# A change to a kernel

A Trainium2 kernel in raw Bass. Each change is traced through the code before it is run; then its result is given, and at the end why.

## The inputs

From the reference program:

~~~python
kernel_name = 'mk_gnn_resnorm_d4_gnn_r64_f66bf6'
~~~

The reference program's inputs, by name, type and shape:

~~~text
x: float32 [100000, 64]
src: int32 [25000]
dst: int32 [25000]
edge_attr_3: float32 [25000, 3]
L0_gnn_Wd1: float32 [3, 64]
L0_gnn_bd1: float32 [64]
L0_gnn_g1: float32 [64]
L0_gnn_b1: float32 [64]
L0_gnn_Wd2: float32 [64, 64]
L0_gnn_bd2: float32 [64]
L0_gnn_g2: float32 [64]
L0_gnn_b2: float32 [64]
L0_gnn_W1: float32 [64, 64]
L0_gnn_W2: float32 [64, 64]
L0_gnn_W3: float32 [64, 64]
L1_gnn_W_l: float32 [64, 64]
L1_gnn_W_r: float32 [64, 64]
L1_gnn_b: float32 [64]
L1_gnn_gamma: float32 [64]
L1_gnn_beta: float32 [64]
L2_gnn_W: float32 [1, 128]
L2_gnn_b: float32 [1]
L3_gnn_W1: float32 [128, 64]
L3_gnn_b1: float32 [128]
L3_gnn_W2: float32 [128, 128]
L3_gnn_b2: float32 [128]
L3_gnn_W3: float32 [64, 128]
L3_gnn_b3: float32 [64]
~~~

## The kernel

This version passes the check below. Parts that the changes do not touch are left out, as marked.

~~~python
import math
import concourse.bass as bass
from concourse import mybir
from contextlib import ExitStack
F32 = mybir.dt.float32
I32 = mybir.dt.int32
BF16 = mybir.dt.bfloat16
ALU = mybir.AluOpType
ACT = mybir.ActivationFunctionType
AX = mybir.AxisListType.X
N = 100000
E = 25000
C = 64
H = 128
P = 128
CT = 4
CE = CT * P
ITERS = -(-E // (2 * CE))
EP = ITERS * 2 * CE
NT = EP // P
ST = 10
NODE_ROWS = 8
DN = P * NODE_ROWS
D_FULL = N // DN
# ... lines 25 to 29 left out
GELU = "gelu_and_others"
LN_EXP = "natural_log_exp_and_others"
# ... lines 32 to 34 left out
    def sb(self, name, shape, dt=F32):
        return self.ctx.enter_context(self.nc.sbuf_tensor(name, shape, dt))
    def dram(self, name, shape, dt=F32):
        return self.nc.dram_tensor(name, shape, dt, kind="Internal").ap()
class Stage:
# ... lines 40 to 45 left out
    def sb(self, name, shape, dt=F32):
        return self.ctx.enter_context(self.nc.sbuf_tensor(f"{self.name}_{name}", shape, dt))
    def ps(self, name, shape, dt=F32):
        return self.ctx.enter_context(self.nc.psum_tensor(f"{self.name}_{name}", shape, dt))
    def sem(self, name):
        s = self.nc.alloc_semaphore(f"{self.name}_{name}")
        self.sems.append(s)
        return s
    def pair(self, name):
        return [self.sem(f"{name}0"), self.sem(f"{name}1")]
# ... lines 56 to 61 left out
def groups(ap, n):
    return ap.rearrange("p (n f) -> p n f", n=n)
def over(ap, f):
    return ap.unsqueeze(2).to_broadcast([ap.shape[0], ap.shape[1], f])
def row(ap, n):
    return ap.rearrange("(a n) -> a n", a=1)
def build(nc, a, out):
    ctx = ExitStack()
    with ctx:
        k = Plan(nc, ctx)
        k.ident = k.sb("ident", [P, P])
        k.ones = k.sb("ones", [P, H])
        k.same = k.sb("same", [P, EP], BF16)
# ... lines 75 to 82 left out
        k.rcount = k.sb("rcount", [P, NT])
        k.ones3 = k.sb("ones3", [3, P], BF16)
        k.parts = k.sb("parts", [9, 2 * H + C], BF16)
        k.eps = k.sb("eps", [P, 4])
        k.minus = k.sb("minus", [P, P])
        k.center = k.sb("center", [P, P])
# ... lines 89 to 95 stand in the diff
        k.wcat = k.sb("wcat", [P, C])
        k.wbn = k.sb("wbn", [P, C])
        k.wbn_r = k.sb("wbn_r", [P, P])
        k.bnrow = k.sb("bnrow", [1, 3, C])
        k.shift = k.sb("shift", [1, NODE_ROWS, C])
        k.w_att_s = k.sb("w_att_s", [P, C])
# ... lines 102 to 112 left out
        k.mlp = k.dram("mlp", (C, EP))
        k.x1 = k.dram("x1", (N, C))
# ... lines 115 to 137 left out
def index_stage(nc, k, a):
    Q = NT // 2
    with Stage(nc, "ix") as g:
# ... lines 141 to 151 left out
        dsteps = g.sem("dsteps"); dturned = g.sem("dturned"); dlogs = g.sem("dlogs"); roots_out = g.sem("roots_out")
        cuts = g.sem("cuts")
# ... lines 154 to 156 left out
        loaded = g.sem("loaded"); ends_in = g.sem("ends_in"); none_in = g.sem("none_in")
        consts = g.sem("consts"); wsteps = g.sem("wsteps"); esteps = g.sem("esteps"); turned = g.sem("turned")
        tables = g.sem("tables"); win_in = g.pair("win_in"); win_used = g.pair("win_used")
        filled = g.sem("filled"); zeros = g.sem("zeros"); made = g.sem("made")
        dstp = a["dstp"]
        with nc.Block() as block:
            n_loads = []
            @block.sync
            def _(sp):
                def load(dst, src):
                    sp.dma_start(dst, src).then_inc(loaded, 16)
                    n_loads.append(1)
# ... lines 169 to 171 left out
                for h in range(2):
                    rows = slice(C * h, C * h + C)
                    load(k.w_logit[0:C, rows], a["L0_gnn_W2"])
                    load(k.w_logit[C:P, rows], a["L0_gnn_W1"])
                    for n, name in enumerate(("g1", "b1", "g2", "b2")):
                        load(k.col[rows, n:n + 1], a["L0_gnn_" + name].rearrange("(n a) -> n a", a=1))
                    load(k.w1[rows, :], a["W1T"])
# ... lines 179 to 187 stand in the diff
                for n, name in enumerate(("b", "gamma", "beta")):
                    load(k.bnrow[:, n, :], row(a["L1_gnn_" + name], C))
                load(k.w_att_s[:, :], a["L2_gnn_W"][:, 0:C].to_broadcast([P, C]))
                load(k.w_att_d[:, :], a["L2_gnn_W"][:, C:P].to_broadcast([P, C]))
                load(k.b_att[:, :], row(a["L2_gnn_b"], 1).to_broadcast([P, 1]))
                load(k.col[:, 4:5], a["L3_gnn_b1"].rearrange("(n a) -> n a", a=1))
# ... lines 194 to 196 left out
                load(k.b1row[:, :], row(a["L3_gnn_b1"], H).to_broadcast([P, H]))
                for at, name, n in ((0, "b1", H), (H, "b2", H), (2 * H, "b3", C)):
                    load(bfull[:, at:at + n], row(a["L3_gnn_" + name], n).to_broadcast([9, n]))
                load(k.b3[:, :], row(a["L3_gnn_b3"], C).to_broadcast([P, C]))
                sp.wait_ge(none_in, 1)
                sp.dma_start(k.where.rearrange("(q n) a -> q (n a)", q=80), none[:, :]).then_inc(filled, 16)
                with sp.Fori(0, ITERS) as j:
                    for b in range(2):
                        sp.wait_ge(win_used[b], j)
                        sp.dma_start(win[b][:, :], row(dstp[bass.ds((2 * j + b) * CE, CE + 1)], CE + 1)
                                     .to_broadcast([P, CE + 1])).then_inc(win_in[b], 16)
                sp.wait_ge(dsteps, 8)
                for n in range(9):
                    sp.dma_start(row(k.roots[n, :], EP).rearrange("a (q e) -> (a q) e", e=2 * P), rcut[n // 3][:, :])\
# ... lines 211 to 215 left out
            def _(pool):
                gp = nc.gpsimd
                gp.memset(none[:, :], NONE).then_inc(none_in, 1)
                gp.memset(k.wd2[:, :], 0.0).then_inc(zeros, 1)
                gp.memset(k.ident[:, :], 0.0)
# ... lines 221 to 225 left out
                gp.memset(k.eps[:, 3:4], 1.0).then_inc(consts, 1)
# ... lines 227 to 230 left out
            def _(pe):
# ... lines 232 to 237 left out
                i.then_inc(turned, 1)
# ... lines 239 to 243 left out
                nc.tensor.matmul(pc[:, :], crow[:, 2, 0:Q], k.ones[0:1, 0:1], start=True, stop=True).then_inc(dturned, 1)
# ... lines 245 to 263 left out
            def _(dve):
# ... lines 265 to 276 left out
                dve.wait_ge(turned, 1)
# ... lines 278 to 347 left out
def reuse(eng, sem, value):
    if not (isinstance(value, int) and value == 0):
        eng.wait_ge(sem, value)
def last_of(j, b):
    return 2 * j + (b + 1)
def mlp_and_gram_stage(nc, k, a):
    with Stage(nc, "mg") as g:
# ... lines 355 to 361 stand in the diff
        zs = [g.sb(f"zs{b}", [P, CT]) for b in range(2)]
        q = g.sb("q", [P, NT])
        act = [g.sb(f"act{b}", [P, CE // 2]) for b in range(2)]
        pz = [g.ps(f"pz{b}", [P, CT * C]) for b in range(2)]
# ... lines 366 to 372 stand in the diff
                e[n, layer] = g.sem(f"{n}{layer}")
# ... lines 374 to 380 stand in the diff
        pG = g.ps("pG", [P, P + 1])
# ... lines 382 to 402 stand in the diff
                        at = bass.ds((2 * j + b) * ST, ST)
                        pool.wait_ge(put_done[b], 16 * ST * j)
                        gp.tensor_copy(stage_i[b][:, :], k.put[:, at])
                        gp.tensor_copy(stage_v[b][:, :], edge[:, at]).then_inc(staged, 1)
                        pool.wait_ge(staged, last_of(j, b))
                        pool.sem_inc(passed, 1)
                        for t in range(ST):
                            gp.indirect_dma_start(
# ... lines 411 to 415 left out
                with pool.Fori(0, NT // (2 * ST)) as j:
                    for b in range(2):
                        at = bass.ds((2 * j + b) * ST, ST)
                        gp.tensor_copy(stage_i[b][:, :], k.src[:, at]).then_inc(staged, 1)
# ... lines 420 to 422 left out
                        for t in range(ST):
                            gp.indirect_dma_start(
                                out=stage_v[b][:, t:t + 1], out_offset=None, in_=k.where,
                                in_offset=bass.IndirectOffsetOnAxis(ap=stage_i[b][:, t:t + 1], axis=0),
                                bounds_check=bound, oob_is_err=False).then_inc(got[b], 16)
                    for b in range(2):
                        pool.wait_ge(got[b], 16 * ST * j + 16 * ST)
                        gp.tensor_copy(k.pos[:, bass.ds((2 * j + b) * ST, ST)], stage_v[b][:, :])\
# ... lines 431 to 449 stand in the diff
                            sp.wait_ge(d["cen"], 2 * q - 2)
                        sp.dma_start(X[w][b][0:p, :], node_rows(a["x"], 2 * q + b, p)).then_inc(x_in[w][b], 16)
# ... lines 452 to 458 stand in the diff
                    load(2 * j + 2, 0)
                    store(2 * j, 0)
                    load(2 * j + 3, 1)
                    store(2 * j + 1, 1)
# ... lines 463 to 468 stand in the diff
                    sp.wait_ge(x1_out[1][b], seen(pairs - 2, 1))
# ... lines 470 to 483 stand in the diff
                        i = t.matmul(pz[b][:, n * P:n * P + P], act[b][:, n * P:n * P + P], k.wd2[:, :],
                                     start=False, stop=n == CT // 2 - 1, skip_group_check=True)
# ... lines 486 to 531 stand in the diff
                    act_.wait_ge(e["sumsq", layer], 2 * ITERS)
                    s.activation(q[:, :], q[:, :], ACT.Ln, scale=1.0 / C, bias=k.eps[:, 0:1]).then_inc(var_ln, 1)
                    act_.wait_ge(var_ln, layer)
                    s.activation(q[:, :], q[:, :], ACT.Exp, scale=-0.5).then_inc(dev, 1)
# ... lines 536 to 563 stand in the diff
                        reuse(act_, d["sumsq"], 2 * q)
                        s.activation(Q[b][0:p, :], Y[w][b][0:p, :], ACT.Square).then_inc(d["sq"], 1)
                    for b, p in enumerate(sizes(q)):
                        act_.wait_ge(d["sumsq"], last_of(q, b))
                        s.activation(st[b][0:p, 1, :], st[b][0:p, 1, :], ACT.Ln, scale=1.0 / C,
                                     bias=k.eps[0:p, 0:1]).then_inc(d["ln"], 1)
# ... lines 570 to 581 stand in the diff
                def center_edges(j, layer):
                    for b in range(2):
                        dve.wait_ge(e["prod", layer], last_of(j, b))
                        v.tensor_reduce(out=zs[b][:, :], in_=groups(pz[b][:, :], CT), op=ALU.add, axis=AX)\
                            .then_inc(e["sum", layer], 1)
                    for b in range(2):
                        dve.wait_ge(e["sum", layer], last_of(j, b))
                        v.scalar_tensor_tensor(groups(z[:, bass.ds((2 * j + b) * CT * C, CT * C)], CT),
                                               over(zs[b][:, :], C), -1.0 / C, groups(pz[b][:, :], CT),
                                               ALU.mult, ALU.add).then_inc(e["cen", layer], 1)
                def sum_edges(j, layer):
                    for b in range(2):
                        dve.wait_ge(e["sq", layer], last_of(j, b))
                        dve.sem_inc(passed_dve, 1)
                        v.tensor_reduce(out=q[:, bass.ds((2 * j + b) * CT, CT)], in_=groups(zq[b][:, :], CT),
# ... lines 597 to 617 stand in the diff
                        dve.wait_ge(x_in[w][b], seen(q, w))
                        v.tensor_reduce(out=st[b][0:p, 0, :], in_=groups(X[w][b][0:p, :], NODE_ROWS),
                                        op=ALU.add, axis=AX).then_inc(d["sum"], 1)
                    for b, p in first:
                        dve.wait_ge(d["sum"], last_of(q, b))
                        v.scalar_tensor_tensor(groups(Y[w][b][0:p, :], NODE_ROWS), over(st[b][0:p, 0, :], C),
                                               -1.0 / C, groups(X[w][b][0:p, :], NODE_ROWS), ALU.mult, ALU.add)\
                            .then_inc(d["cen"], 1)
                    for b, p in second:
                        dve.wait_ge(d["dev"], last_of(r, b))
# ... lines 628 to 646 stand in the diff
                dve.wait_ge(dev, 4)
                v.tensor_tensor(k.gram[0:C, 0:C], pG[0:C, 0:C], lower[:, 0:C], ALU.add)
                v.tensor_tensor(k.gram[0:C, P:P + 1], pG[0:C, P:P + 1], lower[:, C:C + 1], ALU.add)
def node_rows(ap, chunk, parts):
    v = ap[bass.ds(chunk * DN, parts * NODE_ROWS)]
    return v.rearrange("(p n) f -> p (n f)", n=NODE_ROWS)
def attention_stage(nc, k, a):
    with Stage(nc, "at") as g:
        pairs = lambda name, shape, dt=F32: [g.sb(f"{name}{b}", shape, dt) for b in range(2)]
        both = lambda name, shape, dt=F32: [pairs(f"{name}{w}", shape, dt) for w in range(2)]
# ... lines 657 to 664 left out
        S = pairs("S", [P, CE])
        Y = both("Y", [P, 2 * CT * C])
        N1 = pairs("N1", [P, 2 * CT * C])
        Q = pairs("Q", [P, 2 * CT * C])
        Z = pairs("Z", [P, CT * C])
# ... lines 670 to 672 left out
        st = pairs("st", [P, 3, 2 * CT])
# ... lines 674 to 678 left out
        pG = g.ps("pG", [P, P + 1])
        got = [g.pair(f"got{w}_") for w in range(2)]; mlp_in = [g.pair(f"mlp_in{w}_") for w in range(2)]
        s1_out = g.pair("s1_out"); d1_out = g.pair("d1_out")
        e = {n: g.sem(n) for n in ("staged", "passed", "zeros", "starts", "turned", "ends", "anew", "products", "logits", "values",
# ... lines 683 to 695 left out
        with nc.Block() as block:
            @block.gpsimd
            def _(pool):
                gp = nc.gpsimd
                for w in range(2):
                    for b in range(2):
                        gp.memset(W[w][b][:, :], 0.0).then_inc(e["zeros"], 1)
                bound = pool.to_reg(N - 1)
                pool.wait_ge(e["zeros"], 4)
                def gather(q, w):
                    for b in range(2):
                        at = bass.ds((2 * q + b) * CT, CT)
                        if not isinstance(q, int) or q >= 2:
                            pool.wait_ge(e["turned"], 2 * q - 2)
                            pool.wait_ge(e["cen"], 2 * q - 2)
                        gp.tensor_copy(idx[w][b][:, 0:CT], k.src[:, at])
                        gp.tensor_copy(idx[w][b][:, CT:2 * CT], k.dst[:, at]).then_inc(e["staged"], 1)
# ... lines 713 to 729 left out
            def _(sp):
                def load(q, w):
                    for b in range(2):
                        if not isinstance(q, int) or q >= 2:
                            sp.wait_ge(e["weighed"], 2 * q - 2)
                        for h in (low, high):
                            sp.dma_start(V[w][b][h, :], k.mlp[:, bass.ds((2 * q + b) * CE, CE)])\
                                .then_inc(mlp_in[w][b], 16)
                def step(q, r, w):
                    if q is not None:
                        if not isinstance(q, int):
                            load(q + 1, 1 - w)
                        for b in range(2):
                            sp.wait_ge(e["norm"], last_of(q, b))
                            sp.dma_start(one(by_chunk(k.s1), 2 * q + b), ends(N1[b])[:, :, 0, :]).then_inc(s1_out[b], 16)
                    if r is not None:
                        for b in range(2):
                            sp.wait_ge(e["znorm"], last_of(r, b))
                            sp.dma_start(one(by_chunk(k.d1), 2 * r + b), groups(Z[b][:, :], CT)).then_inc(d1_out[b], 16)
# ... lines 749 to 762 left out
            def _(pe):
                t = nc.tensor
                def step(q, r, w):
                    if q is not None:
                        for b in range(2):
# ... lines 768 to 772 left out
                            i.then_inc(e["turned"], 1)
# ... lines 774 to 778 left out
                    if r is not None:
# ... lines 780 to 784 left out
                        for b in range(2):
                            pe.wait_ge(e["masked"], last_of(r, b))
                            for n in range(CT // 2):
                                m = em[b][:, n * P:n * P + P]
                                first = isinstance(r, int) and r == 0 and b == 0 and n == 0
                                end = isinstance(r, int) and r == ITERS - 1 and b == 1 and n == CT // 2 - 1
                                t.matmul(pG[:, 0:P], m, m, start=first, stop=end, skip_group_check=True)
                                i = t.matmul(pG[:, P:P + 1], m, k.ones[:, 0:1], start=False, stop=end,
                                             skip_group_check=True)
# ... lines 794 to 802 left out
            def _(act):
                s = nc.scalar
                s.preload_act_table_set(LN_EXP)
                def step(q, r, w):
                    first = [] if q is None else range(2)
                    second = [] if r is None else range(2)
                    for b in first:
                        act.wait_ge(e["turned"], last_of(q, b))
# ... lines 811 to 815 left out
                    for b in first:
                        act.wait_ge(e["cen"], last_of(q, b))
                        reuse(act, e["sumsq"], 2 * q)
                        s.activation(Q[b][:, :], Y[w][b][:, :], ACT.Square).then_inc(e["sq"], 1)
                    for b in first:
                        act.wait_ge(e["sumsq"], last_of(q, b))
                        s.activation(st[b][:, 1, :], st[b][:, 1, :], ACT.Ln, scale=1.0 / C, bias=k.eps[:, 0:1])\
                            .then_inc(e["ln"], 1)
                    for b in first:
                        act.wait_ge(e["ln"], last_of(q, b))
                        s.activation(st[b][:, 2, :], st[b][:, 1, :], ACT.Exp, scale=-0.5).then_inc(e["dev"], 1)
# ... lines 827 to 833 left out
                    for b in second:
                        act.wait_ge(e["zcen"], last_of(r, b))
                        reuse(act, e["zsumsq"], 2 * r)
                        s.activation(R[b][:, :], Z[b][:, :], ACT.Square).then_inc(e["zsq"], 1)
# ... lines 838 to 851 left out
            def _(dve):
# ... lines 853 to 857 left out
                def step(q, r, w):
# ... lines 859 to 873 left out
                    for b in first:
                        dve.wait_ge(e["sum"], last_of(q, b))
                        v.scalar_tensor_tensor(groups(Y[w][b][:, :], 2 * CT), over(st[b][:, 0, :], C), -1.0 / C,
                                               groups(W[w][b][:, :], 2 * CT), ALU.mult, ALU.add).then_inc(e["cen"], 1)
# ... lines 878 to 882 left out
                    for b in first:
                        dve.wait_ge(e["sq"], last_of(q, b))
                        v.tensor_reduce(out=st[b][:, 1, :], in_=groups(Q[b][:, :], 2 * CT), op=ALU.add, axis=AX)\
                            .then_inc(e["sumsq"], 1)
# ... lines 887 to 912 left out
                    for b in second:
                        dve.wait_ge(e["zsum"], last_of(r, b))
                        v.scalar_tensor_tensor(groups(Z[b][:, :], CT), over(zt[b][:, 0, :], C), -1.0 / C,
                                               groups(Z[b][:, :], CT), ALU.mult, ALU.add).then_inc(e["zcen"], 1)
# ... lines 917 to 927 left out
                    for b in first:
                        dve.wait_ge(e["dev"], last_of(q, b))
                        reuse(dve, s1_out[b], 16 * q)
                        v.tensor_tensor(groups(N1[b][:, :], 2 * CT), groups(Y[w][b][:, :], 2 * CT),
                                        over(st[b][:, 2, :], C), ALU.mult).then_inc(e["norm"], 1)
# ... lines 933 to 979 left out
def override_rows(nc, pool, k, table, width, idx, landing, sems, trips, bound):
    gp = nc.gpsimd
    with pool.Fori(0, trips) as j:
        for b in range(2):
            pool.wait_ge(sems["copied"][b], 16 * j)
            gp.tensor_copy(idx[b][:, :], k.pos[:, bass.ds((2 * j + b) * CT, CT)]).then_inc(sems["staged"], 1)
# ... lines 986 to 995 left out
def mean_stage(nc, k):
    with Stage(nc, "me") as g:
        pairs = lambda name, shape, dt=F32: [g.sb(f"{name}{b}", shape, dt) for b in range(2)]
        both = lambda name, shape, dt=F32: [pairs(f"{name}{w}", shape, dt) for w in range(2)]
        W = both("W", [P, CT * C])
        X = both("X", [P, CE])
        S = pairs("S", [C, CE])
# ... lines 1003 to 1005 left out
        pG = g.ps("pG", [P, P + 1])
# ... lines 1007 to 1010 left out
        with nc.Block() as block:
# ... lines 1012 to 1080 left out
            def _(dve):
# ... lines 1082 to 1088 left out
                def step(q, w):
                    for b in range(2):
                        at = bass.ds((2 * q + b) * CE, CE)
# ... lines 1092 to 1113 left out
def batch_norm_stage(nc, k):
    with Stage(nc, "bn") as g:
# ... lines 1116 to 1119 left out
        prod = g.sem("prod"); steps = g.sem("steps"); ln = g.sem("ln"); fold = g.sem("fold")
# ... lines 1121 to 1178 left out
def update_stage(nc, k):
    Q2 = NT // 2
    G = 2 * CT
    with Stage(nc, "up") as g:
        pairs = lambda name, shape, dt=F32: [g.sb(f"{name}{b}", shape, dt) for b in range(2)]
        both = lambda name, shape, dt=F32: [pairs(f"{name}{w}", shape, dt) for w in range(2)]
# ... lines 1185 to 1194 left out
        st = pairs("st", [P, 5, G])
        sc = pairs("sc", [P, CT])
        dot = g.sb("dot", [P, NT])
        more = g.sb("more", [Q2, 2 * P]); cum = g.sb("cum", [Q2, 2 * P])
# ... lines 1199 to 1210 left out
        with nc.Block() as block:
            @block.sync
            def _(sp):
                def load(q, w, used=True):
                    for b in range(2):
                        i = 2 * q + b
                        if used:
                            sp.wait_ge(e["mixed"], 2 * q + (b - 3))
                        sp.dma_start(ends(X[w][b])[:, :, 0, :], one(by_chunk(k.d1), i)).then_inc(x_in[w][b], 16)
                        sp.dma_start(ends(X[w][b])[:, :, 1, :], one(by_chunk(k.agg), i)).then_inc(x_in[w][b], 16)
                        sp.dma_start(groups(R[w][b][:, :], CT), one(by_chunk(k.s1), i)).then_inc(x_in[w][b], 16)
# ... lines 1222 to 1242 left out
            def _(pe):
                t = nc.tensor
                def turn(q, w, b):
                    pe.wait_ge(x_in[w][b], ring_uses(q, w, 48))
                    reuse(pe, e["flat"], 2 * q)
                    for n in range(CT):
                        t.transpose(pX[b][:, n * P:n * P + P], X[w][b][:, n * P:n * P + P], k.ident[:, :])
                    for n in range(CT // 2):
                        i = t.transpose(pX[b][:, (CT + n) * P:(CT + n) * P + P], R[w][b][:, n * P:n * P + P],
                                        k.ident[:, :])
                    i.then_inc(e["turned"], 1)
# ... lines 1254 to 1274 left out
                def mix(r, w, b):
# ... lines 1276 to 1281 left out
                    t.matmul(pY[b][:, CT * C:], k.ident[:, :], R[w][b][:, :], start=False, stop=True,
                             skip_group_check=True).then_inc(e["mixed"], 1)
# ... lines 1284 to 1312 left out
            def _(act):
# ... lines 1314 to 1338 left out
                def dev(r, b):
# ... lines 1340 to 1374 left out
            def _(dve):
# ... lines 1376 to 1391 left out
                def norm(r, b):
# ... lines 1393 to 1458 left out
def attention2_stage(nc, k):
# ... lines 1460 to 1462 left out
    with Stage(nc, "a2") as g:
        ring = lambda name, shape, dt=F32: [g.sb(f"{name}{w}", shape, dt) for w in range(2)]
        rows = g.sb("rows", [P, NT * C])
# ... lines 1466 to 1470 left out
        S = [g.sb(f"S{b}", [C, CE]) for b in range(2)]
# ... lines 1472 to 1474 left out
        st = g.sb("st", [P, 2, G])
        more, ahead, behind, cumf, cumb, pre_f, pre_b, zero, lg, mf, mb, top, ex, sf, sb_, al = (
            g.sb(n, [Q2, 2 * P]) for n in ("more", "ahead", "behind", "cumf", "cumb", "pre_f", "pre_b", "zero",
                                           "lg", "mf", "mb", "top", "ex", "sf", "sb", "al"))
# ... lines 1479 to 1492 left out
        with nc.Block() as block:
# ... lines 1494 to 1510 left out
                def load(q, w, used=True):
                    if used:
                        sp.wait_ge(e["back"], q - 1)
                    sp.dma_start(groups(D[w][:, :], G), one(by_pair(k.d2), q)).then_inc(own_in[w], 16)
# ... lines 1515 to 1532 left out
            def _(pe):
# ... lines 1534 to 1555 left out
                def turn(q, w):
                    pe.wait_ge(e["scaled"], q + 1)
                    for b in range(2):
                        if not isinstance(q, int) or q >= 1:
                            pe.wait_ge(e["summed"], 2 * q + (b - 1))
                        for n in range(CT):
                            m = (b * CT + n) * C
                            i = t.matmul(pA[b][0:C, n * P:n * P + P], WS[w][:, m:m + C], k.ident[:, :],
                                         start=True, stop=True)
                        i.then_inc(e["turned"], 1)
# ... lines 1566 to 1728 left out
def gcn1_stage(nc, k):
    with Stage(nc, "g1") as g:
        pairs = lambda name, shape, dt=F32: [g.sb(f"{name}{b}", shape, dt) for b in range(2)]
        both = lambda name, shape, dt=F32: [pairs(f"{name}{w}", shape, dt) for w in range(2)]
# ... lines 1733 to 1743 left out
        with nc.Block() as block:
# ... lines 1745 to 1751 left out
                def load(q, w, used=True):
                    for b in range(2):
                        i = 2 * q + b
                        if used:
                            sp.wait_ge(e["turned"], 2 * q + (b - 3))
                        sp.dma_start(ends(W[w][b])[:, :, 0, :], one(by_chunk(k.s3), i)).then_inc(landed[w][b], 16)
                        sp.dma_start(ends(W[w][b])[:, :, 1, :], one(by_chunk(k.d3), i)).then_inc(own_in[w][b], 16)
# ... lines 1759 to 1835 left out
            def _(dve):
# ... lines 1837 to 1839 left out
                def step(q, w):
                    for b in range(2):
                        at = bass.ds((2 * q + b) * CE, CE)
# ... lines 1843 to 1854 left out
def gcn2_stage(nc, k):
    with Stage(nc, "g2") as g:
        pairs = lambda name, shape, dt=F32: [g.sb(f"{name}{b}", shape, dt) for b in range(2)]
        both = lambda name, shape, dt=F32: [pairs(f"{name}{w}", shape, dt) for w in range(2)]
# ... lines 1859 to 1863 left out
        S = pairs("S", [P, CE])
        HS = pairs("HS", [P, CE])
        HD = pairs("HD", [P, CE])
        Z = pairs("Z", [P, 2 * CT * C])
# ... lines 1868 to 1873 left out
        with nc.Block() as block:
# ... lines 1875 to 1980 left out
            def _(dve):
# ... lines 1982 to 1984 left out
                def step(q, w):
                    for b in range(2):
                        at = bass.ds((2 * q + b) * CE, CE)
# ... lines 1988 to 1999 left out
def output_stage(nc, k, out):
    with Stage(nc, "ou") as g:
        pairs = lambda name, shape, dt=F32: [g.sb(f"{name}{b}", shape, dt) for b in range(2)]
        both = lambda name, shape, dt=F32: [pairs(f"{name}{w}", shape, dt) for w in range(2)]
# ... lines 2004 to 2010 left out
        st = pairs("st", [P, 5, CT])
# ... lines 2012 to 2018 left out
        with nc.Block() as block:
# ... lines 2020 to 2045 left out
                def load(q, w, used=True):
                    for b in range(2):
                        i = 2 * q + b
                        if used:
                            sp.wait_ge(e["turned"], 2 * q + (b - 3))
                        sp.dma_start(ends(W[w][b])[:, :, 0, :], one(by_chunk(k.s5), i)).then_inc(landed[w][b], 16)
                        sp.dma_start(ends(W[w][b])[:, :, 1, :], one(by_chunk(k.d5), i)).then_inc(own_in[w][b], 16)
                    for b in range(2):
                        i = 2 * q + b
                        if used:
                            sp.wait_ge(e["totals"], 2 * q + (b - 3))
                        sp.dma_start(rr[w][b][:, :], k.roots[:, bass.ds(i * CE, CE)]).then_inc(own_in[w][b], 16)
                        if used:
                            sp.wait_ge(e["mixed"], 2 * q + (b - 3))
                        sp.dma_start(groups(X3[w][b][:, :], CT), one(by_chunk(k.x3), i)).then_inc(own_in[w][b], 16)
# ... lines 2061 to 2116 left out
            def _(dve):
# ... lines 2118 to 2123 left out
                def step(q, w):
                    for b in range(2):
                        at = bass.ds((2 * q + b) * CE, CE)
# ... lines 2127 to 2168 left out
def dense_stage(nc, k, out):
    with Stage(nc, "de") as g:
        pairs = lambda name, shape, dt=F32: [g.sb(f"{name}{b}", shape, dt) for b in range(2)]
# ... lines 2172 to 2183 left out
        st = pairs("st", [P, 9, G])
# ... lines 2185 to 2206 left out
        with nc.Block() as block:
            @block.sync
            def _(sp):
                def load(q, w):
                    for b in range(2):
                        if not isinstance(q, int) or q >= 2:
                            sp.wait_ge(e["added"], 2 * q - 2)
                        p = sizes(q)[b]
                        sp.dma_start(X[w][b][0:p, :], node_rows(k.x1, 2 * q + b, p)).then_inc(x_in[w][b], 16)
# ... lines 2216 to 2237 left out
            def _(pe):
                t = nc.tensor
                def step(q, r, s, w):
# ... lines 2241 to 2258 left out
                    if r is not None:
# ... lines 2260 to 2266 left out
                        for b in range(2):
                            pe.wait_ge(e["flat3"], last_of(r, b))
                            reuse(pe, e["less"], 2 * r)
                            for h in range(2):
                                rows = slice(h * C, h * C + C)
# ... lines 2272 to 2370 left out
            def _(pool):
                gp = nc.gpsimd
# ... lines 2373 to 2403 left out
                        v.tensor_reduce(out=st[b][p, 0, :], in_=g8(Q, b, p), op=ALU.add, axis=AX).then_inc(e["sumsq"], 1)
# ... lines 2405 to 2471 left out
~~~

## The check

Each version is built for the chip and then run in the instruction-level simulator with its race detector on. The run must end, and the outputs must be finite and agree with the reference within bounds. A version can fail by a data race, a semaphore race, a deadlock, NaN or inf, wrong values, a read of memory that it has not written, or a refusal by the build. The simulator fills memory that was never written with NaN and refuses most reads of bytes that still belong to an earlier tile.

## Change 1, to the kernel above

~~~diff
--- before.py
+++ after.py
@@ -89,7 +89,7 @@
         k.halves = k.sb("halves", [P, 2])
         k.w_logit = k.sb("w_logit", [P, P])
         k.w_value = k.sb("w_value", [P, P])
-        k.wd1 = k.sb("wd1", [4, C])
+        k.wd1 = k.sb("wd1", [100, C])
         k.wd2 = k.sb("wd2", [P, P])
         k.bd2 = k.sb("bd2", [1, CT, C])
         k.col = k.sb("col", [P, 8])
@@ -179,9 +179,9 @@
                     load(k.col[rows, 6:7], a["L3_gnn_b3"].rearrange("(n a) -> n a", a=1))
                     load(k.wd2[rows, rows], a["L0_gnn_Wd2"])
                 load(k.w_value[0:C, C:P], a["L0_gnn_W3"])
-                load(k.wd1[0:3, :], a["L0_gnn_Wd1"])
-                load(k.wd1[3:4, :], row(a["L0_gnn_bd1"], C))
                 for n in range(CT):
+                    load(k.wd1[32 * n:32 * n + 3, :], a["L0_gnn_Wd1"])
+                    load(k.wd1[32 * n + 3:32 * n + 4, :], row(a["L0_gnn_bd1"], C))
                     load(k.bd2[:, n, :], row(a["L0_gnn_bd2"], C))
                 load(k.wcat[0:C, :], a["L1_gnn_W_r"])
                 load(k.wcat[C:P, :], a["L1_gnn_W_l"])
@@ -355,7 +355,7 @@
         edge = g.sb("edge", [P, NT], I32)
         stage_i = [g.sb(f"stage_i{b}", [P, ST], I32) for b in range(2)]
         stage_v = [g.sb(f"stage_v{b}", [P, ST], I32) for b in range(2)]
-        attr = [g.sb(f"attr{b}", [4, CE]) for b in range(2)]
+        attr = g.sb("attr", [P, 2 * ITERS * P])
         z = g.sb("z", [P, NT * C], F32)
         zn = [g.sb(f"zn{b}", [P, CT * C]) for b in range(2)]
         zq = [g.sb(f"zq{b}", [P, CT * C]) for b in range(2)]
@@ -366,7 +366,7 @@
         pt = [g.ps(f"pt{b}", [P, CE // 2]) for b in range(2)]
         pos_sems = g.pair("put_done"), g.pair("got"), g.sem("staged"), g.sem("passed"), g.sem("copied")
         ones_in = g.sem("ones_in"); passed_dve = g.sem("passed_dve")
-        attr_in = g.pair("attr_in"); mlp_out = g.pair("mlp_out")
+        attr_in = g.sem("attr_in"); mlp_out = g.pair("mlp_out")
         e = {}
         for layer in (1, 2):
             for n in ("prod", "sum", "cen", "sq", "sumsq", "scaled", "turned", "gelu"):
@@ -374,7 +374,7 @@
         var_ln = g.sem("var_ln"); dev = g.sem("dev")
         X = [[g.sb(f"x{w}{b}", [P, NODE_ROWS * C]) for b in range(2)] for w in range(2)]
         Y = [[g.sb(f"y{w}{b}", [P, NODE_ROWS * C]) for b in range(2)] for w in range(2)]
-        Z = [[g.sb(f"z{w}{b}", [P, NODE_ROWS * C]) for b in range(2)] for w in range(2)]
+        Z = [[g.sb(f"z{w}{b}", [P, NODE_ROWS // 2 * (P + 1)]) for b in range(2)] for w in range(2)]
         Q = [g.sb(f"sq{b}", [P, NODE_ROWS * C]) for b in range(2)]
         st = [g.sb(f"st{b}", [P, 3, NODE_ROWS]) for b in range(2)]
         lower = g.sb("lower", [C, C + 1])
@@ -382,21 +382,22 @@
         x_in = [g.pair(f"x_in{w}_") for w in range(2)]; x1_out = [g.pair(f"x1_out{w}_") for w in range(2)]
         d = {n: g.sem("d_" + n) for n in ("sum", "cen", "sq", "sumsq", "ln", "dev", "norm", "gram")}
         pairs = D_FULL // 2 + 1
-        assert D_FULL % 2 == 1 and pairs % 2 == 1
+        ones_z = g.sem("ones_z")
+        assert D_FULL % 2 == 1 and pairs % 2 == 1 and pairs // 2 + 1 == ITERS
         def sizes(q):
             return (P, D_REST) if isinstance(q, int) and q == pairs - 1 else (P, P)
         def seen(q, w):
             return 8 * q + (8 if w else 16)
+        def twos(tile, p):
+            return groups(tile[0:p, :], NODE_ROWS // 2)[:, :, 0:P]
         with nc.Block() as block:
             @block.gpsimd
             def _(pool):
                 put_done, got, staged, passed, copied = pos_sems
                 gp = nc.gpsimd
-                for b in range(2):
-                    gp.memset(attr[b][:, :], 1.0).then_inc(ones_in, 1)
-                pool.wait_ge(ones_in, 2)
                 gp.iota(edge[:, :], pattern=[[P, NT]], base=0, channel_multiplier=1).then_inc(copied, 1)
                 pool.wait_ge(copied, 1)
+                pool.wait_ge(attr_in, 16 * CT)
                 bound = pool.to_reg(N - 1)
                 with pool.Fori(0, NT // (2 * ST)) as j:
                     for b in range(2):
@@ -431,19 +432,6 @@
                             .then_inc(copied, 1)
             @block.sync
             def _(sp):
-                sp.wait_ge(ones_in, 2)
-                with sp.Fori(0, ITERS) as j:
-                    for b in range(2):
-                        sp.wait_ge(e["prod", 1], 2 * j)
-                        sp.dma_start(attr[b][0:3, :], a["attrT"][:, bass.ds((2 * j + b) * CE, CE)])\
-                            .then_inc(attr_in[b], 16)
-                with sp.Fori(0, ITERS) as j:
-                    for b in range(2):
-                        sp.wait_ge(e["gelu", 2], last_of(j, b))
-                        rows = k.mlp[:, bass.ds((2 * j + b) * CE, CE)].rearrange("c (n h e) -> c n h e", h=2, e=P)
-                        for h in range(2):
-                            sp.dma_start(rows[:, :, h, :], groups(act[b][C * h:C * h + C, :], CT // 2))\
-                                .then_inc(mlp_out[b], 16)
                 def load(q, w):
                     for b, p in enumerate(sizes(q)):
                         if not isinstance(q, int) or q >= 2:
@@ -452,7 +440,13 @@
                 def store(q, w):
                     for b, p in enumerate(sizes(q)):
                         sp.wait_ge(d["norm"], last_of(q, b))
-                        sp.dma_start(node_rows(k.x1, 2 * q + b, p), Z[w][b][0:p, :]).then_inc(x1_out[w][b], 16)
+                        sp.dma_start(groups(node_rows(k.x1, 2 * q + b, p), NODE_ROWS // 2), twos(Z[w][b], p))\
+                            .then_inc(x1_out[w][b], 16)
+                sp.wait_ge(ones_in, 1)
+                tiles = a["attrT"].rearrange("r (i n e) -> n r i e", n=CT, e=P)
+                for n in range(CT):
+                    sp.dma_start(attr[32 * n:32 * n + 3, :].rearrange("r (i e) -> r i e", e=P), tiles[n])\
+                        .then_inc(attr_in, 16)
                 load(0, 0)
                 load(1, 1)
                 with sp.Fori(0, pairs // 2 - 1) as j:
@@ -463,6 +457,13 @@
                 load(pairs - 1, 0)
                 for q in range(pairs - 3, pairs):
                     store(q, q % 2)
+                with sp.Fori(0, ITERS) as j:
+                    for b in range(2):
+                        sp.wait_ge(e["gelu", 2], last_of(j, b))
+                        rows = k.mlp[:, bass.ds((2 * j + b) * CE, CE)].rearrange("c (n h e) -> c n h e", h=2, e=P)
+                        for h in range(2):
+                            sp.dma_start(rows[:, :, h, :], groups(act[b][C * h:C * h + C, :], CT // 2))\
+                                .then_inc(mlp_out[b], 16)
                 for b in range(2):
                     sp.wait_ge(mlp_out[b], 32 * ITERS)
                     sp.wait_ge(x1_out[0][b], seen(pairs - 1, 0))
@@ -470,14 +471,18 @@
             @block.tensor
             def _(pe):
                 t = nc.tensor
-                def first_layer(j, b):
-                    pe.wait_ge(e["cen", 1], 2 * j)
-                    for n in range(CT):
-                        i = t.matmul(pz[b][:, n * C:n * C + C], attr[b][:, n * P:n * P + P], k.wd1[:, :],
-                                     start=True, stop=True)
-                    i.then_inc(e["prod", 1], 1)
+                def first_layer(j):
+                    for b in range(2):
+                        reuse(pe, e["cen", 1], 2 * j)
+                        at = (2 * j + b) * P
+                        for n in range(CT):
+                            rows = slice(32 * n, 32 * n + 4)
+                            i = t.matmul(pz[b][:, n * C:n * C + C], attr[rows, at:at + P], k.wd1[rows, :],
+                                         start=True, stop=True)
+                        i.then_inc(e["prod", 1], 1)
                 def second_layer(j, b):
-                    pe.wait_ge(e["cen", 2], 2 * j)
+                    pe.wait_ge(e["gelu", 1], last_of(j, b))
+                    reuse(pe, e["cen", 2], 2 * j)
                     t.matmul(pz[b][:, :], k.ones[0:1, :], k.bd2[:, :, :].rearrange("a n c -> a (n c)"),
                              start=True, stop=False, skip_group_check=True)
                     for n in range(CT // 2):
@@ -486,46 +491,49 @@
                     i.then_inc(e["prod", 2], 1)
                 def turn(j, b, layer):
                     pe.wait_ge(e["scaled", layer], last_of(j, b))
-                    pe.wait_ge(e["gelu", layer], 2 * j)
+                    reuse(pe, e["gelu", layer], 2 * j)
                     for n in range(CT // 2):
                         i = t.transpose(pt[b][:, n * P:n * P + P], zn[b][:, n * P:n * P + P], k.ident[:, :])
                     i.then_inc(e["turned", layer], 1)
-                with pe.Fori(0, ITERS) as j:
-                    for b in range(2):
-                        pe.wait_ge(attr_in[b], 16 * j + 16)
-                        first_layer(j, b)
-                with pe.Fori(0, ITERS) as j:
-                    for b in range(2):
-                        turn(j, b, 1)
-                    for b in range(2):
-                        pe.wait_ge(e["gelu", 1], last_of(j, b))
-                        second_layer(j, b)
-                with pe.Fori(0, ITERS) as j:
-                    for b in range(2):
-                        turn(j, b, 2)
                 def gram(q, w):
                     for b, p in enumerate(sizes(q)):
+                        if isinstance(q, int) and q == 0:
+                            pe.wait_ge(ones_z, 4)
                         pe.wait_ge(d["norm"], last_of(q, b))
                         for n in range(NODE_ROWS // 2):
                             first = isinstance(q, int) and q == 0 and b == 0 and n == 0
                             end = isinstance(q, int) and q == pairs - 1 and b == 1 and n == NODE_ROWS // 2 - 1
-                            rows = Z[w][b][0:p, n * P:n * P + P]
-                            t.matmul(pG[:, 0:P], rows, rows, start=first, stop=end, skip_group_check=True)
-                            i = t.matmul(pG[:, P:P + 1], rows, k.ones[0:p, 0:1], start=False, stop=end,
-                                         skip_group_check=True)
+                            rows = Z[w][b][0:p, n * (P + 1):(n + 1) * (P + 1)]
+                            i = t.matmul(pG[:, :], rows[:, 0:P], rows, start=first, stop=end, skip_group_check=True)
                         i.then_inc(d["gram"], 1)
+                pe.wait_ge(attr_in, 16 * CT)
+                first_layer(0)
                 gram(0, 0)
-                with pe.Fori(0, pairs // 2 - 1) as j:
+                for j in range(pairs // 2 - 1):
                     gram(2 * j + 1, 1)
+                    first_layer(j + 1)
                     gram(2 * j + 2, 0)
                 gram(pairs - 2, 1)
+                first_layer(ITERS - 1)
                 gram(pairs - 1, 0)
+                for b in range(2):
+                    turn(0, b, 1)
+                with pe.Fori(0, ITERS - 1) as j:
+                    for b in range(2):
+                        second_layer(j, b)
+                    for b in range(2):
+                        turn(j + 1, b, 1)
+                for b in range(2):
+                    second_layer(ITERS - 1, b)
+                with pe.Fori(0, ITERS) as j:
+                    for b in range(2):
+                        turn(j, b, 2)
             @block.scalar
             def _(act_):
                 s = nc.scalar
                 def square_edges(j, b, layer):
                     act_.wait_ge(e["cen", layer], last_of(j, b))
-                    act_.wait_ge(e["sumsq", layer], 2 * j)
+                    reuse(act_, e["sumsq", layer], 2 * j)
                     s.activation(zq[b][:, :], z[:, bass.ds((2 * j + b) * CT * C, CT * C)], ACT.Square)\
                         .then_inc(e["sq", layer], 1)
                 def deviations(layer):
@@ -536,28 +544,11 @@
                 def gelu(j, b, layer):
                     act_.wait_ge(e["turned", layer], last_of(j, b))
                     if layer == 1:
-                        act_.wait_ge(e["prod", 2], 2 * j)
+                        reuse(act_, e["prod", 2], 2 * j)
                     else:
                         act_.wait_ge(mlp_out[b], 32 * j)
                     s.activation(act[b][:, :], pt[b][:, :], ACT.Gelu, scale=k.col[:, 2 * layer - 2:2 * layer - 1],
                                  bias=k.col[:, 2 * layer - 1:2 * layer]).then_inc(e["gelu", layer], 1)
-                s.preload_act_table_set(LN_EXP)
-                with act_.Fori(0, ITERS) as j:
-                    for b in range(2):
-                        square_edges(j, b, 1)
-                deviations(1)
-                s.preload_act_table_set(GELU)
-                with act_.Fori(0, ITERS) as j:
-                    for b in range(2):
-                        gelu(j, b, 1)
-                    for b in range(2):
-                        square_edges(j, b, 2)
-                deviations(2)
-                s.preload_act_table_set(GELU)
-                with act_.Fori(0, ITERS) as j:
-                    for b in range(2):
-                        gelu(j, b, 2)
-                s.preload_act_table_set(LN_EXP)
                 def deviate(q, w):
                     for b, p in enumerate(sizes(q)):
                         act_.wait_ge(d["cen"], last_of(q, b))
@@ -570,12 +561,35 @@
                     for b, p in enumerate(sizes(q)):
                         act_.wait_ge(d["ln"], last_of(q, b))
                         s.activation(st[b][0:p, 2, :], st[b][0:p, 1, :], ACT.Exp, scale=-0.5).then_inc(d["dev"], 1)
+                def squares(j):
+                    for b in range(2):
+                        square_edges(j, b, 1)
+                s.preload_act_table_set(LN_EXP)
                 deviate(0, 0)
+                squares(0)
                 with act_.Fori(0, pairs // 2 - 1) as j:
                     deviate(2 * j + 1, 1)
                     deviate(2 * j + 2, 0)
+                    squares(j + 1)
                 deviate(pairs - 2, 1)
                 deviate(pairs - 1, 0)
+                squares(ITERS - 1)
+                deviations(1)
+                s.preload_act_table_set(GELU)
+                for b in range(2):
+                    gelu(0, b, 1)
+                with act_.Fori(0, ITERS - 1) as j:
+                    for b in range(2):
+                        gelu(j + 1, b, 1)
+                    for b in range(2):
+                        square_edges(j, b, 2)
+                for b in range(2):
+                    square_edges(ITERS - 1, b, 2)
+                deviations(2)
+                s.preload_act_table_set(GELU)
+                with act_.Fori(0, ITERS) as j:
+                    for b in range(2):
+                        gelu(j, b, 2)
             @block.vector
             def _(dve):
                 v = nc.vector
@@ -597,21 +611,10 @@
                                         op=ALU.add, axis=AX).then_inc(e["sumsq", layer], 1)
                 def scale_edges(j, layer):
                     for b in range(2):
-                        dve.wait_ge(e["turned", layer], 2 * j)
+                        reuse(dve, e["turned", layer], 2 * j)
                         v.tensor_tensor(groups(zn[b][:, :], CT), groups(z[:, bass.ds((2 * j + b) * CT * C, CT * C)], CT),
                                         over(q[:, bass.ds((2 * j + b) * CT, CT)], C), ALU.mult)\
                             .then_inc(e["scaled", layer], 1)
-                with dve.Fori(0, ITERS) as j:
-                    center_edges(j, 1)
-                    sum_edges(j, 1)
-                dve.wait_ge(dev, 1)
-                with dve.Fori(0, ITERS) as j:
-                    scale_edges(j, 1)
-                    center_edges(j, 2)
-                    sum_edges(j, 2)
-                dve.wait_ge(dev, 2)
-                with dve.Fori(0, ITERS) as j:
-                    scale_edges(j, 2)
                 def step(q, r, w):
                     first, second = ([] if n is None else list(enumerate(sizes(n))) for n in (q, r))
                     for b, p in first:
@@ -628,19 +631,43 @@
                         if not isinstance(r, int) or r >= 2:
                             dve.wait_ge(d["gram"], 2 * r - 2)
                             dve.wait_ge(x1_out[1 - w][b], seen(r, 1 - w) - 16)
-                        v.tensor_tensor(groups(Z[1 - w][b][0:p, :], NODE_ROWS), groups(Y[1 - w][b][0:p, :], NODE_ROWS),
-                                        over(st[b][0:p, 2, :], C), ALU.mult).then_inc(d["norm"], 1)
+                        v.tensor_tensor(twos(Z[1 - w][b], p).rearrange("p n (h f) -> p n h f", h=2),
+                                        Y[1 - w][b][0:p, :].rearrange("p (n h f) -> p n h f", h=2, f=C),
+                                        st[b][0:p, 2, :].rearrange("p (n h) -> p n h", h=2).unsqueeze(3)
+                                        .to_broadcast([p, NODE_ROWS // 2, 2, C]), ALU.mult).then_inc(d["norm"], 1)
                     for b, p in first:
                         dve.wait_ge(d["sq"], last_of(q, b))
                         v.tensor_reduce(out=st[b][0:p, 1, :], in_=groups(Q[b][0:p, :], NODE_ROWS),
                                         op=ALU.add, axis=AX).then_inc(d["sumsq"], 1)
+                for w in range(2):
+                    for b in range(2):
+                        v.memset(Z[w][b][:, :], 1.0).then_inc(ones_z, 1)
+                dve.wait_ge(ones_z, 4)
+                v.memset(attr[:, :], 1.0).then_inc(ones_in, 1)
                 step(0, None, 0)
+                center_edges(0, 1)
                 step(1, 0, 1)
+                sum_edges(0, 1)
                 with dve.Fori(0, pairs // 2 - 1) as j:
                     step(2 * j + 2, 2 * j + 1, 0)
+                    center_edges(j + 1, 1)
                     step(2 * j + 3, 2 * j + 2, 1)
+                    sum_edges(j + 1, 1)
                 step(pairs - 1, pairs - 2, 0)
+                center_edges(ITERS - 1, 1)
                 step(None, pairs - 1, 1)
+                sum_edges(ITERS - 1, 1)
+                dve.wait_ge(dev, 1)
+                scale_edges(0, 1)
+                with dve.Fori(0, ITERS - 1) as j:
+                    scale_edges(j + 1, 1)
+                    center_edges(j, 2)
+                    sum_edges(j, 2)
+                center_edges(ITERS - 1, 2)
+                sum_edges(ITERS - 1, 2)
+                dve.wait_ge(dev, 2)
+                with dve.Fori(0, ITERS) as j:
+                    scale_edges(j, 2)
                 dve.wait_ge(d["gram"], 2 * pairs)
                 v.memset(k.gram[:, :], 0.0).then_inc(dev, 1)
                 v.tensor_copy(lower[:, :], pG[C:P, C:P + 1]).then_inc(dev, 1)
~~~

### Trace

1. Hunks in order.
- `k.wd1` grows from [4, C] to [100, C]; four copies loaded at partitions 0, 32, 64, 96.
- `attr` becomes one [128, 6400] fp32 tile; `attr_in` one semaphore.
- `Z` rows grow from 512 to 4·129 = 516; new `ones_z`, `twos`, assert.
- Pool: `attr` memsets removed; waits `attr_in` ≥ 64.
- SP: per-chunk `attr` loads replaced by four DMAs; `x1` store reads `twos`; `mlp` store loop moved last.
- PE: `first_layer(j)` slices partitions 32n..32n+3; `gram` merged to one matmul of 129 columns; order changed.
- ACT: `deviate` and `squares` interleaved; layer-1 `gelu` runs one trip ahead.
- DVE: memsets of `Z` and `attr`; `step` interleaved with edge work; `scale_edges` one trip ahead.

2. Constants. ITERS = ⌈25000/1024⌉ = 25, EP = 25600, NT = 200, D_FULL = 97, pairs = 49; 49//2+1 = 25, so the assert holds. Loops of 23 trips give edge trips 0, 1..23, 24 and node trips 0, 1..46, 47, 48. Space: `attr` takes 25,600 bytes per partition against 4,096 before. The total cannot be formed, since `k` tiles are left out.

3. Loads and initial bytes. `loaded` is counted through `n_loads`; the waits on it are left out. `tiles[n]` is [3, 50, 128] with column i·512 + n·128 + e, the same columns as the old `attr[b][:, n*P:n*P+P]` for chunk i = 2j+b; `at = (2*j+b)*P` ends at 6400. Order: `v.memset(attr...)` → `ones_in` 1 → SP DMAs → `attr_in` 64 → PE. Row 32n+3 keeps 1.0 and meets `bd1` in `k.wd1[32*n+3]`. Unwritten `wd1` rows are never read. The wait of 64 is the full count of four DMAs.

4. `first_layer` operands. For n = 0..3, `rows = slice(32*n, 32*n+4)` puts both operands at partitions 0, 32, 64, 96. The Trainium skill, TensorE: Matmul & The Clock Gate, says the row tile position follows the operands' start partition, allows 0/32/64/96, and that matmuls in distinct row groups run concurrently. So the operands are legal, and the four matmuls are now four different row tiles; the old code used row tile 0 only.

5. Where do they write? `pz[b]` is [128, 256] fp32, 1,024 bytes per partition. Outputs are columns 0–63, 64–127, 128–191, 192–255, all 128 partitions, so every quadrant. 1,024 bytes cannot span four 2 KiB banks, so at least two of the four outputs share a bank whatever the address. Is anything between them? The loop over n holds no wait; only `i.then_inc(e["prod", 1], 1)` follows the last. The Trainium skill, PSUM — Partial Sum Buffer, states that different row tiles must not access one bank at the same time, that software must synchronise them, and that two such TensorE writes to one bank and quadrant raise the collision error at 4 or more columns. Here there are 64 columns. This occurs at `first_layer(0)`, b = 0, the PE's first work in this stage, on every schedule. A PSUM bank conflict.

6. Merged `gram`. Moving operand 129 columns, output `pG` 516 bytes, within a bank's size. Column 128 of each group keeps the memset 1.0, because `twos` writes only 0:P; it reproduces `k.ones[0:p, 0:1]`. DVE waits `ones_z` 4 before writing `Z`, PE waits the same at q = 0. `start=first` only once. `first_layer` now issues `start=True` into `pz` between accumulating `gram` matmuls; this would clear `pG`'s bits if the two shared a bank. PSUM placement is not printed, so this stays a possibility, later than step 5.

7. `pz` reuse in layer 1. `reuse(pe, e["cen",1], 2*j)`: j = 1 waits 2, both centerings of trip 0; j = 24 waits 48. `second_layer(0,b)` waits `gelu,1` ≥ b+1, which follows `turned` ← `scaled` ← `dev` ≥ 1 ← `sumsq,1` = 50 ← `sq` ← `cen,1`. The last layer-1 readers are done.

8. Node-phase deadlock test. DVE `step(1,0,1)` needs `d["dev"]` of trip 0, from `deviate(0)`, which needs `sumsq` from `step(0)`: earlier. `sum_edges(0)` needs `squares(0)`, which needs `center_edges(0)`, earlier on DVE. Loop j = 0: `step(2,1)` needs `deviate(1)`, whose `sumsq` came in `step(1,0,1)`. `center_edges(1)` needs `first_layer(1)`, behind `gram(1)`, which needs `norm` of r = 1 from `step(2,1)`: earlier. `step(3,2)` waits `gram` ≥ 2 and `x1_out` of q = 0; SP reaches `store(0,0)` after `load(2,0)`, which waits `cen` ≥ 2. `sum_edges(1)` needs `squares(1)` after `deviate(2)`, whose `sumsq` came in `step(2,1)`. Tail: `first_layer(24)` follows `gram(47)`, fed by `step(48,47,0)`, just before `center_edges(24)`. No cycle.

9. Layer 2 with the lookahead. `scale_edges(j+1,1)` waits `turned,1` ≥ 2j+2, so `zn` was read by turn j. `turn(j+1)` waits `gelu,1` ≥ 2j+2 before overwriting `pt`. `gelu(j+1)` waits `prod,2` ≥ 2j+2, so `act` was read by `second_layer(j)`, which PE issues before `turn(j+1)`. `center_edges(j,2)` overwrites `z` chunk j read by `scale_edges(j,1)` one trip earlier; it waits `prod,2`, downstream of that `scaled`. `sum_edges(j,2)` overwrites `q` likewise downstream. `sum_edges(j,2)` needs `square_edges(j,2)`, behind `gelu(j+1)`, which needs `scale_edges(j+1)`, earlier on DVE. Counts end at 50.

10. Moved and removed waits. Pool loses its own `ones_in` wait with its memsets; `attr_in` 64 is reachable. `gelu(0,b,2)` waits `mlp_out` ≥ 0; `act` was last read by `second_layer(24)`, covered through `sumsq,2` = 50. SP's `mlp` loop starts after `store(48)`, which depends only on the node phase. `dev` counts 1, 2, then two DVE increments to 4; the final `pG` read keeps `dve.wait_ge(d["gram"], 2*pairs)` = 98.

11. Weighing. Semaphore counts, data layout and cross-engine ordering close. An SBUF overflow or a shared `pz`/`pG` bank is possible but not shown. The four row-tiled matmuls of `first_layer` into one `pz[b]` with no wait are certain and come first at run time. Forecast: a PSUM bank conflict, reported as a data race.

Verdict before the run: it fails with a data race (chance of passing: 22 in 100).

### Result

The version failed with a data race.

~~~text
PsumBankConflict: PSUM bank conflict (core 0): PE WRITE(mg_pz0) and the earlier PE WRITE(mg_pz0) both use PSUM bank 0, partitions 0-31, and nothing orders them: the earlier instruction is PE instruction #14 and engine PE is only synchronized with PE instructions through #13. PSUM collision: two Tensor Engine matmuls from different row tiles (stationary operands at SBUF partitions 0 and 32, tiling mode 32x128) write the same PSUM bank quadrant (partitions 0-127 and 0-127) without ordering. The PE array runs different row tiles of one tiling mode concurrently; on trn2 this is NRT error 1004 (PSUM_COLLISION) at 4 or more fp32 columns per matmul and silently wrong sums at 1-2 columns.
Prior Instruction I-641 :  PE Matmult wait:S[mg_attr_in]>=64 out=[dt.float32@mg_pz0_set:[[256, 128], [1, 64]]] in=[dt.float32@wd1_set:[[64, 4], [1, 64]], dt.float32@mg_attr_set:[[6400, 4], [1, 128]]] start_tensor_calc=True stop_tensor_calc=True tile_size=(32, 128) tile_position=(0, 0) 
Current Instruction I-642 :  PE Matmult out=[dt.float32@mg_pz0_set+64:[[256, 128], [1, 64]]] in=[dt.float32@wd1_set+2048:[[64, 4], [1, 64]], dt.float32@mg_attr_set+204800:[[6400, 4], [1, 128]]] start_tensor_calc=True stop_tensor_calc=True tile_size=(32, 128) tile_position=(32, 0) 
~~~

## Trying a fix

Step 5 already found this fault: `first_layer` puts its four row tiles into one `pz[b]` with no wait between them. The message names `mg_pz0`, bank 0, instructions #13 and #14, and stationary partitions 0 and 32. A repair must order each matmul after its predecessor's completion.

~~~diff
--- before.py
+++ after.py
@@ -383,5 +383,5 @@
         d = {n: g.sem("d_" + n) for n in ("sum", "cen", "sq", "sumsq", "ln", "dev", "norm", "gram")}
         pairs = D_FULL // 2 + 1
-        ones_z = g.sem("ones_z")
+        ones_z = g.sem("ones_z"); laid = g.sem("laid")
         assert D_FULL % 2 == 1 and pairs % 2 == 1 and pairs // 2 + 1 == ITERS
         def sizes(q):
@@ -478,6 +478,10 @@
                         for n in range(CT):
                             rows = slice(32 * n, 32 * n + 4)
+                            if n > 0:
+                                pe.wait_ge(laid, (2 * j + b) * (CT - 1) + n)
                             i = t.matmul(pz[b][:, n * C:n * C + C], attr[rows, at:at + P], k.wd1[rows, :],
                                          start=True, stop=True)
+                            if n < CT - 1:
+                                i.then_inc(laid, 1)
                         i.then_inc(e["prod", 1], 1)
                 def second_layer(j, b):
~~~

Matmuls 0, 1 and 2 of each chunk increment `laid`, and matmuls 1, 2 and 3 wait for exactly the increments issued so far, so no two row tiles overlap in one `pz[b]`. Every `j` given to `first_layer` is an integer, and the count ends at 150. One more semaphore is used. A bank shared by `pz[0]`, `pz[1]` or `pG`, or a later race hidden by this early stop, remains the risk; the earlier version's overlapping accesses make a bank shared by `pz[0]` and `pz[1]` unlikely. Chance of passing: 82 in 100.

The patched version passed the check.

The run confirms that the wait on `laid` removes the conflict, and the check found no second fault behind it; the patched version was not run on a chip. The patch cures the fault and gives up the overlap of the four row tiles within one `pz[b]`, which that bank never allowed. The wait was not the only repair, as the "must" above says: outputs of different row tiles placed in different banks need no order between them.

## Why change 1 failed

The rule is in the message and in the Trainium skill, PSUM — Partial Sum Buffer: different row tiles run concurrently, and software must order their writes to one bank and quadrant. Before the change, the same four matmuls also had no wait, but `attr[b]` and `k.wd1` both started at partition 0, so all shared one row tile. A chip would be harmed: at 64 columns per matmul both sources give error 1004.

The trace in hindsight. Steps 4 and 5 decided it, and their facts hold. Step 5 claimed only that at least two outputs share a bank; the message names the outputs of n = 0 and n = 1. The space doubt of step 2 is settled, since the version built and ran. Step 3 rested on left-out waits on `loaded`. Step 10 is wrong that `store(48)` depends only on the node phase: on the DVE `step(None, pairs - 1, 1)` comes after `center_edges(ITERS - 1, 1)`, which waits for `first_layer(ITERS - 1)`. That adds no cycle, since step 8 follows the same order. Step 6 rested on unprinted PSUM placement; the patched version leaves `first_layer` between the `gram` matmuls and passed, so a shared `pz`/`pG` bank is likely absent. It also leaves the orderings of steps 7 to 10 as they were, and it raised no race or deadlock.

To carry over. When a change moves small-K matmul operands to partitions 32, 64 or 96, list the PSUM bank and quadrants that each matmul writes: writes from different row tiles of one tiling mode to one bank and quadrant need a wait or an explicit drain between them, unless they are moved to different banks or quadrants.
